# A change to a kernel

A Trainium2 kernel in raw Bass. Each change is traced through the code before it is run; then its result is given, and at the end why.

## The kernel

This version passes the check below. Lines that stand in the diff are not repeated here, as marked.

~~~python
from contextlib import ExitStack
import concourse.bass as bass
from concourse import mybir
F32 = mybir.dt.float32
F32R = mybir.dt.float32r
I32 = mybir.dt.int32
ACT = mybir.ActivationFunctionType
ALU = mybir.AluOpType
P = 128
BATCH, D = 2048, 128
NT = 26
# ... lines 12 to 18 stand in the diff
KP = ROWS_HOT // KT
NH, NC = len(HOT), len(COLD)
TILES = 2
# ... lines 22 to 28 stand in the diff
GG = 4
STEPS = GT // GG
GM = (J - 1) * NS + NV
HALF = KT // 2
HALVES = 2 * NH
H1, H2 = 512, 256
M1, M2 = H1 // P, H2 // P
NPAIR = NV * (NV - 1) // 2
TURNS = (NV - 1) // 2
ODD = [(n, m) for m in range(1, NV, 2) for n in range(m)]
EVEN = [(n, m) for m in range(2, NV, 2) for n in range(m)]
UP = 64
REST_ODD, REST_EVEN = len(ODD) - P, len(EVEN) - P
K3 = UP + REST_EVEN
ZW = P + K3
ZK = 3
ZROWS = (P, P, K3, P)
# ... lines 46 to 56 stand in the diff
    return D + a * NV - a * (a + 1) // 2 + b - a - 1
def zt_blocks(i):
    low, high = i * i, i * (i + 1)
    out = [(0, 0, 2 * i + 1, low)]
    here = min(max(P - high, 0), 2 * i + 2)
    if here:
        out.append((1, 0, here, high))
    if here < 2 * i + 2:
        out.append((1, here, 2 * i + 2, high + here + UP))
    return out
def dlrm_kernel(nc, idx, ids_rows, dense_t, hot_tables, cold_tables, w1_pairs, w1_dense, b1, w2, b2, w3, out):
    ctx = ExitStack()
    with ctx:
        def sb(name, shape, dt=F32):
            return ctx.enter_context(nc.sbuf_tensor(name, shape, dt))
        def sem(name):
            return ctx.enter_context(nc.semaphore(name))
        ident = sb("ident", [P, P])
        ones = sb("ones", [P, 1])
        row_no_i = sb("row_no_i", [P, KT], I32)
        row_no = sb("row_no", [P, KT])
        idx_sb = sb("idx_sb", [P, 2, TILES, NC], I32)
        ids_b = sb("ids_b", [P, 2, CHUNK], I32)
        tab_hi = sb("tab_hi", [P, NH, KT, D], F32R)
        tab_lo = sb("tab_lo", [P, NH, KT, D], F32R)
        onehot = sb("onehot", [P, 2, HALF, CHUNK], F32R)
        rows = sb("rows", [P, TILES, NC, D])
        X = sb("X", [P, 2, TILES * P * NS])
# ... lines 85 to 91 stand in the diff
        w1_lo = sb("w1_lo", [P, ZK + 1, H1], F32R)
        w2_hi = sb("w2_hi", [P, M1, H2], F32R)
        w2_lo = sb("w2_lo", [P, M1, H2], F32R)
        w3_sb = sb("w3_sb", [P, M2])
        b1_sb = sb("b1_sb", [P, M1])
        b2_sb = sb("b2_sb", [P, M2])
        h1_f = sb("h1_f", [P, 2, CHUNK])
        h1_hi = sb("h1_hi", [P, M1, CHUNK], F32R)
# ... lines 100 to 112 stand in the diff
            k = 2 * (item - ZK - 1)
            return w2_part[:, k:k + 2, :].rearrange("p k n -> p (k n)")
        ps_ids = ctx.enter_context(nc.psum_tensor("ps_ids", [P, 2, CHUNK], F32))
        ps_hot = ctx.enter_context(nc.psum_tensor("ps_hot", [P, 512], F32))
        ps_xt = ctx.enter_context(nc.psum_tensor("ps_xt", [P, 2, 512], F32))
        ps_g = ctx.enter_context(nc.psum_tensor("ps_g", [P, 2, 512], F32))
        ps_m = ctx.enter_context(nc.psum_tensor("ps_m", [P, 2, 512], F32))
# ... lines 120 to 133 stand in the diff
        blanks_ready = sem("blanks_ready")
        iota_ready = sem("iota_ready")
        row_no_ready = sem("row_no_ready")
        hot_hi_ready = sem("hot_hi_ready")
        hot_ready = sem("hot_ready")
        wd_ready = sem("wd_ready")
        w_hi_ready = sem("w_hi_ready")
        w_ready = sem("w_ready")
        onehot_ready = sem("onehot_ready")
        onehot_used = sem("onehot_used")
        hot_in_x = sem("hot_in_x")
        dense_in_x = sem("dense_in_x")
        xt_done = sem("xt_done")
        xt_in_x = sem("xt_in_x")
        gram_done = sem("gram_done")
        gram_in_g = sem("gram_in_g")
        tri_done = sem("tri_done")
        zt_dve = sem("zt_dve")
        zt_act = sem("zt_act")
        z_done = sem("z_done")
        z_hi_ready = sem("z_hi_ready")
        z_ready = sem("z_ready")
        zd_ready = sem("zd_ready")
        h1_done = sem("h1_done")
        h1_f_ready = sem("h1_f_ready")
        h1_hi_ready = sem("h1_hi_ready")
        h1_ready = sem("h1_ready")
        h2_done = sem("h2_done")
        h2_ready = sem("h2_ready")
        hw_first = sem("hw_first")
        hw_ready = sem("hw_ready")
        y_done = sem("y_done")
        y_ready = sem("y_ready")
        stored = sem("stored")
        block = ctx.enter_context(nc.Block())
        def all_chunks(eng, chunk):
            chunk(0, 0, 0)
            with eng.Fori(0, CHUNKS // 2 - 1) as i:
# ... lines 172 to 181 stand in the diff
            return (ps_m[:, 1, :], ps_m[:, 0, :], ps_xt[:, 1, :], ps_xt[:, 0, :])[i]
        def pack_triangle(copy, i):
            for o, turn in enumerate(TRI[i]):
                for upper, n0, n1, col in zt_blocks(turn):
                    half = slice(UP * upper, UP * upper + GROUPS)
                    last = copy(Zt[half, :, col:col + n1 - n0],
                                tri_bank(i)[half, o * P:(o + 1) * P]
                                .rearrange("p (j n) -> p j n", j=J)[:, :, n0:n1])
            return last
        def z_parts(i, z):
            ps = ps_m[:, MLP_BANK["z", i], :].rearrange("p (j u g) -> p u j g", j=J, u=2)
            zz = z[:, :, :].rearrange("p k (j g) -> p k j g", j=J)
            if i == 0:
                return [(zz[:, upper, :, :], ps[:, upper, :, :]) for upper in range(2)]
            return [(zz[0:REST_ODD, 2, :, :], ps[0:REST_ODD, 0, :, :]), (zz[UP:K3, 2, :, :], ps[UP:K3, 1, :, :])]
        def load_w(eng, item):
            if item == 0:
                eng.dma_start(h1_stage, w1_dense[0:P, :]).then_inc(w_loaded[item], 16)
                eng.dma_start(h2_stage, w1_dense[P:2 * P, :]).then_inc(w_loaded[item], 16)
            elif item <= ZK:
                eng.dma_start(w_raw[item], w1_pairs[(item - 1) * P:item * P, :]).then_inc(w_loaded[item], 16)
            else:
                k = 2 * (item - ZK - 1)
                eng.dma_start(w_raw[item].rearrange("p (k n) -> p k n", k=2),
                              w2[k * P:(k + 2) * P, :].rearrange("(k p) n -> p k n", p=P)
                              ).then_inc(w_loaded[item], 16)
        @block.sync
        def _(sp):
            def load_idx(c, x):
# ... lines 211 to 228 stand in the diff
                         ).then_inc(small_loaded, 16)
            sp.dma_start(b2_sb[:, :], b2.rearrange("(k p) -> p k", p=P), allow_slow_non_contiguous=True
                         ).then_inc(small_loaded, 16)
            def chunk(c, x, n):
                if not is_last(c):
# ... lines 234 to 251 stand in the diff
        def _(pool):
            pool.iota(row_no_i[:, :], pattern=[[1, KT]], base=0, channel_multiplier=KT).then_inc(iota_ready, 1)
            pool.memset(ident[:, :], 0.0).then_inc(ident_zero, 1)
            pool.wait_ge(ident_zero, 1)
            pool.affine_select(out=ident[:, :], in_=ident[:, :], compare_op=ALU.not_equal, fill=1.0,
                               base=0, pattern=[[-1, P]], channel_multiplier=1).then_inc(ident_ready, 1)
            def chunk(c, x, n):
                for t in range(TILES):
                    for q in range(NC):
                        wait = q % GB == 0 and not is_first(c)
                        if wait:
                            pool.wait_ge(xt_done, TB * (TILES * (c - 1) + t) + q // GB + 1)
                        if q == 0:
                            pool.wait_ge(idx_loaded[x][t], 16 * (n + 1))
                        if wait:
                            pool.sem_inc(slots_free, 1)
                        pool.indirect_dma_start(rows[:, t, q, :], None, cold_tables[q],
                                                bass.IndirectOffsetOnAxis(ap=idx_sb[:, x, t, q:q + 1], axis=0)
                                                ).then_inc(gathered[t][q // GB], 16)
            all_chunks(pool, chunk)
        @block.tensor
        def _(pe):
            def hot_step(c, half):
                q, part = half // 2, half % 2
# ... lines 276 to 295 stand in the diff
                if b == 0:
                    pe.wait_ge(hot_in_x, NH * (c + 1))
                    pe.wait_ge(dense_in_x, TILES * (c + 1))
                    pe.wait_ge(xt_in_x, TB * (k + 1))
                if not (is_first(c) and t == 0 and b < 2):
                    pe.wait_ge(gram_in_g, STEPS * k + b - 1)
                for i in range(GG):
                    s0 = (GG * b + i) * J
                    four = x_tile(x, t)[:, s0:s0 + J, :]
                    last = nc.tensor.matmul(ps_g[0:GM, b % 2, i * J * NM:(i + 1) * J * NM],
                                            four.rearrange("p j n -> p (j n)")[:, 0:GM], four[:, :, 1:NV],
                                            start=True, stop=True)
                last.then_inc(gram_done, 1)
            def triangle(c):
                pe.wait_ge(gram_in_g, STEPS * TILES * (c + 1))
                for i, turns in enumerate(TRI):
                    if i < 2 and not is_first(c):
                        pe.wait_ge((h2_ready, y_ready)[i], (M2, 1)[i] * c)
                    elif i >= 2:
                        pe.wait_ge(xt_in_x, TB * (TILES * (c + 1) + (not is_last(c))) + i - 3)
                    for o, turn in enumerate(turns):
                        two = G[0:GM, 2 * turn:2 * turn + 2, :].rearrange("p m g -> p (m g)")
                        last = nc.tensor.transpose(tri_bank(i)[:, o * P:o * P + GM], two, ident[0:GM, 0:GM])
                    last.then_inc(tri_done, 1)
            def three_passes(acc, w_hi, w_lo, x_hi, x_lo, start, stop):
                nc.tensor.matmul(acc, w_hi, x_hi, start=start, stop=False)
                nc.tensor.matmul(acc, w_hi, x_lo, start=False, stop=False)
                return nc.tensor.matmul(acc, w_lo, x_hi, start=False, stop=stop)
            def mlp_item(u, what, i):
                bank = MLP_BANK[what, i]
                acc = ps_m[:, bank, 0:CHUNK]
                cols = slice(i * P, (i + 1) * P)
                if what == "z":
                    pe.wait_ge(zt_dve, 2 * (u + 1))
                    pe.wait_ge(zt_act, 2 * (u + 1))
                    width = (P, K3)[i]
                    for j in range(J):
                        last = nc.tensor.transpose(ps_m[0:width, bank, j * P:(j + 1) * P],
                                                   Zt[:, j, P * i:P * i + width], ident[:, :])
                    last.then_inc(z_done, 1)
                elif what == "h1":
                    if i == 0:
                        pe.wait_ge(zd_ready, u + 1)
                        pe.wait_ge(z_ready, 2 * u + 1)
                    if i >= 2:
                        pe.wait_ge(h1_f_ready, M1 * u + i - 1)
                    for k in (ZK, 0, 1, 2):
                        r = ZROWS[k]
                        if i == 0 and k == 2:
                            pe.wait_ge(z_ready, 2 * u + 2)
                        last = three_passes(acc, w1_hi[0:r, k, cols], w1_lo[0:r, k, cols], z_hi[0:r, k, :],
                                            z_lo[0:r, k, :], k == ZK, k == ZK - 1)
                    last.then_inc(h1_done, 1)
                elif what == "h2":
                    for k in range(M1):
                        if i == 0 and k in (0, M1 - 1):
                            pe.wait_ge(h1_ready, M1 * u + max(k, M1 - 2) + 1)
                        last = three_passes(acc, w2_hi[:, k, cols], w2_lo[:, k, cols], h1_hi[:, k, :],
                                            h1_lo[:, k, :], k == 0, k == M1 - 1)
                    last.then_inc(h2_done, 1)
                else:
                    pe.wait_ge(hw_ready, u + 1)
                    nc.tensor.matmul(ps_m[0:1, bank, 0:CHUNK], ones[:, :], hw[:, :],
                                     start=True, stop=True).then_inc(y_done, 1)
            def chunk(c, x, n):
                for s in range(TILES * STEPS):
                    t, b = divmod(s, STEPS)
                    gram_step(c, x, t, b)
                    if b in TURN_AT:
                        if t < TILES - 1:
                            turn_step(c, t + 1, TURN_AT[b])
                        elif not is_last(c):
# ... lines 368 to 398 stand in the diff
                                       ).then_inc(dense_in_x, 1)
                nc.scalar.copy(X[:, x, :].rearrange("p (s n) -> p s n", n=NS)[:, :, 1 + q],
# ... lines 401 to 409 stand in the diff
                for j in range(J):
                    rows_j = slice(NS * j, min(NS * (j + 1), GM))
                    last = nc.scalar.copy(
                        G[rows_j, :, g0:g0 + GG],
# ... lines 414 to 426 stand in the diff
                elif what == "h1":
                    act.wait_ge(h1_done, M1 * u + i + 1)
                    if i >= 2:
                        act.wait_ge(h1_ready, M1 * u + i - 1)
                    nc.scalar.activation(h1_f[:, i % 2, :], ps_m[:, bank, 0:CHUNK], ACT.Relu,
                                         bias=b1_sb[:, i:i + 1]).then_inc(h1_f_ready, 1)
                    act.wait_ge(h1_f_ready, M1 * u + i + 1)
                    nc.scalar.copy(h1_hi[:, i, :], h1_f[:, i % 2, :]).then_inc(h1_hi_ready, 1)
                elif what == "h2":
                    act.wait_ge(h2_done, M2 * u + i + 1)
                    nc.scalar.activation(h2[:, i, :], ps_m[:, bank, 0:CHUNK], ACT.Relu,
                                         bias=b2_sb[:, i:i + 1]).then_inc(h2_ready, 1)
            def store(u):
                act.wait_ge(y_ready, u + 1)
                act.dma_start(out[bass.ds(u * CHUNK, CHUNK), :].rearrange("s o -> o s"), y_sb[0:1, :]
                              ).then_inc(stored, 16)
            def w_item(i):
                if i == 0:
                    act.wait_ge(wd_ready, 1)
# ... lines 446 to 458 stand in the diff
                for s in range(TILES * STEPS):
                    t, b = divmod(s, STEPS)
                    gram_evac(c, t, b)
                    if b in TURN_AT:
                        if t < TILES - 1:
                            turn_evac(c, x, t + 1, TURN_AT[b])
# ... lines 465 to 477 stand in the diff
            act.wait_ge(iota_ready, 1)
            nc.scalar.copy(row_no[:, :], row_no_i[:, :]).then_inc(row_no_ready, 1)
            for q in range(NH):
                act.dma_start(hot_raw[0:KP, q, :], hot_tables[q].rearrange("(p k) d -> p (k d)", k=KT)
                              ).then_inc(hot_loaded[q], 16)
            def hot_hi(q):
                act.wait_ge(hot_loaded[q], 16)
                nc.scalar.copy(tab_hi[0:KP, q, :, :].rearrange("p k d -> p (k d)"), hot_raw[0:KP, q, :]
                               ).then_inc(hot_hi_ready, 1)
            hot_hi(0)
            hot_hi(1)
            for q in range(NH):
                if q + 2 < NH:
                    hot_hi(q + 2)
                hot_evac(0, 0, q)
# ... lines 493 to 502 stand in the diff
            def onehot_columns(ids, part):
                for k in range(HALF):
                    kk = part * HALF + k
# ... lines 506 to 525 stand in the diff
                    last.then_inc(z_ready, 1)
                elif what == "h1":
                    dve.wait_ge(h1_hi_ready, M1 * u + i + 1)
                    nc.vector.tensor_tensor(h1_lo[:, i, :], h1_f[:, i % 2, :], h1_hi[:, i, :],
                                            ALU.subtract).then_inc(h1_ready, 1)
# ... lines 531 to 536 stand in the diff
                        dve.wait_ge(hw_first, u + 1)
                        nc.vector.scalar_tensor_tensor(hw[:, :], h2[:, i, :], w3_sb[:, i:i + 1], hw[:, :],
# ... lines 539 to 545 stand in the diff
                    dve.wait_ge(w_loaded[i], 32)
                    nc.vector.tensor_tensor(w_raw[0], w_raw[0], h2_stage, ALU.add).then_inc(wd_ready, 1)
                    dve.wait_ge(wd_ready, 1)
# ... lines 549 to 587 stand in the diff
                                        ALU.subtract).then_inc(hot_ready, 1)
            dve.wait_ge(hot_ready, NH)
            dve.wait_ge(onehot_ready, HALVES)
            clear_blanks(1)
            dve.wait_ge(small_loaded, 48)
# ... lines 593 to 599 stand in the diff
    from concourse.bass_utils import run_bass_kernel_spmd
    a = {n: np.asarray(v) for n, v in inputs.items()}
    ids = a["ids"].reshape(CHUNKS, J, TILES, GT, NT)
    idx = np.ascontiguousarray(ids[..., list(COLD)].transpose(3, 1, 0, 2, 4)).reshape(P, CHUNKS * TILES, NC)
    ids_rows = np.ascontiguousarray(ids[..., list(HOT)].transpose(0, 4, 2, 3, 1)).reshape(CHUNKS, NH, CHUNK)
    w1 = a["W_top1"]
    w1_pairs = np.zeros((ZK * P, H1), w1.dtype)
    w1_pairs[0:P] = w1[[w1_row(p) for p in ODD[:P]]]
    w1_pairs[P:2 * P] = w1[[w1_row(p) for p in EVEN[:P]]]
    w1_pairs[2 * P:2 * P + REST_ODD] = w1[[w1_row(p) for p in ODD[P:]]]
    w1_pairs[2 * P + UP:2 * P + K3] = w1[[w1_row(p) for p in EVEN[P:]]]
    arrays = {
        "idx": idx,
        "ids_rows": ids_rows,
        "dense_t": np.ascontiguousarray(a["r_dense_proj"].T),
        "w1_pairs": w1_pairs,
        "w1_dense": np.ascontiguousarray(np.concatenate([w1[0:D], w1[D + NPAIR:]])),
        "b1": a["b_top1"], "w2": a["W_top2"], "b2": a["b_top2"], "w3": a["W_top3"],
    }
    for t in HOT + COLD:
        arrays[f"tbl_{t}"] = a[f"tbl_{t}"]
    nc = bacc.Bacc("TRN2", target_bir_lowering=False, num_devices=1)
    ap = {n: nc.dram_tensor(n, v.shape, mybir.dt.from_np(v.dtype), kind="ExternalInput").ap()
          for n, v in arrays.items()}
    out = nc.dram_tensor("out", (BATCH, 1), F32, kind="ExternalOutput").ap()
    dlrm_kernel(nc, ap["idx"], ap["ids_rows"], ap["dense_t"], [ap[f"tbl_{t}"] for t in HOT],
                [ap[f"tbl_{t}"] for t in COLD], ap["w1_pairs"], ap["w1_dense"], ap["b1"], ap["w2"], ap["b2"],
                ap["w3"], out)
    r = run_bass_kernel_spmd(nc, [arrays], core_ids=[0])
    return r.results[0]["out"]
~~~

## The check

Each version is built for the chip and then run in the instruction-level simulator with its race detector on. The run must end, and the outputs must be finite and agree with the reference within bounds. A version can fail by a data race, a semaphore race, a deadlock, NaN or inf, wrong values, a read of memory that it has not written, or a refusal by the build. The simulator fills memory that was never written with NaN and refuses most reads of bytes that still belong to an earlier tile.

## Change 1, to the kernel above

~~~diff
--- before.py
+++ after.py
@@ -12,7 +12,7 @@
 NV = NT + 1
 NM = NV - 1
 NS = 32
-HOT = (3, 8, 10, 12, 14, 15)
+HOT = (3, 8, 10, 12, 14, 15, 21)
 COLD = tuple(t for t in range(NT) if t not in HOT)
 ROWS_HOT = 1000
 KT = 8
@@ -22,7 +22,7 @@
 CHUNK = TILES * P
 CHUNKS = BATCH // CHUNK
 GB = 4
-TB = NC // GB
+TB = -(-NC // GB)
 J = 4
 GROUPS = CHUNK // J
 GT = GROUPS // TILES
@@ -46,11 +46,12 @@
 TRI = (range(0, 4), range(4, 7), range(7, 10), range(10, 13))
 SLOTS = (0,) + tuple(1 + t for t in HOT) + tuple(1 + t for t in COLD)
 TURN_AT = {STEPS - TB + b: b for b in range(TB)}
-HOT_AT = {s: h for h, s in enumerate(s for s in range(2 * STEPS) if s % 4)}
+HOT_AT = {s: h for h, s in enumerate(s for s in range(2 * STEPS) if s % 8)}
 MLP_ITEMS = [("z", 0), ("z", 1), ("h1", 0), ("h1", 1), ("h1", 2), ("h1", 3), ("h2", 0), ("h2", 1), ("y", 0)]
-MLP_AT = dict(zip((1, 2, 4, 5, 7, 8, 10, 11, 13), MLP_ITEMS))
+MLP_AT = (1, 2, 4, 5, 7, 8, 10, 11, 13)
+MLP_AT_END = (1, 2, 3, 4, 4, 5, 5, 6, 6)
 W_ITEMS = 6
-W_AT = dict(zip((1, 3, 6, 9, 11, 13), range(W_ITEMS)))
+W_AT = dict(zip((1, 3, 5, 8, 10, 12), range(W_ITEMS)))
 MLP_BANK = {item: n % 2 for n, item in enumerate(MLP_ITEMS)}
 def w1_row(pair):
     a, b = sorted((SLOTS[pair[0]], SLOTS[pair[1]]))
@@ -85,7 +86,6 @@
         G = sb("G", [P, NM, GROUPS])
         Zt = sb("Zt", [P, J, ZW])
         dense_x = sb("dense_x", [P, CHUNK])
-        dense_m = sb("dense_m", [P, CHUNK])
         z_hi = sb("z_hi", [P, ZK + 1, CHUNK], F32R)
         z_lo = sb("z_lo", [P, ZK + 1, CHUNK], F32R)
         w1_hi = sb("w1_hi", [P, ZK + 1, H1], F32R)
@@ -100,13 +100,15 @@
         h1_lo = sb("h1_lo", [P, M1, CHUNK], F32R)
         h2 = sb("h2", [P, M2, CHUNK])
         hw = sb("hw", [P, CHUNK])
-        y_sb = sb("y_sb", [1, CHUNK])
-        w_stage = sb("w_stage", [P, 2, H1])
+        y_sb = hw
         hot_raw = X[:, 1, 0:NH * KT * D].rearrange("p (q n) -> p q n", q=NH)
-        ids_first = X[:, 1, NH * KT * D:NH * KT * D + NH * CHUNK].bitcast(I32).rearrange("p (q s) -> p q s", q=NH)
+        ids_first_x = X[:, 1, NH * KT * D:(NH + 1) * KT * D].bitcast(I32).rearrange("p (q s) -> p q s", s=CHUNK)
+        ids_first_g = G[:, :, :].rearrange("p m g -> p (m g)")[:, 0:(NH - 4) * CHUNK].bitcast(I32).rearrange(
+            "p (q s) -> p q s", s=CHUNK)
         h1_stage = h1_f[:, :, :].rearrange("p k s -> p (k s)")
         h2_stage = h2[:, :, :].rearrange("p k s -> p (k s)")
-        w_raw = (h1_stage, w_stage[:, 0, :], w_stage[:, 1, :], h1_stage, h2_stage, w_stage[:, 0, :])
+        zt_stage = Zt[:, :, :].rearrange("p j z -> p (j z)")[:, 0:H1]
+        w_raw = (h1_stage, zt_stage, h1_stage, h2_stage, zt_stage, h1_stage)
         def w_place(w1_part, w2_part, item):
             if item <= ZK:
                 return w1_part[:, (ZK, 0, 1, 2)[item], :]
@@ -120,14 +122,13 @@
         idx_loaded = [[sem(f"idx_loaded_{x}_{t}") for t in range(TILES)] for x in range(2)]
         gathered = [[sem(f"gathered_{t}_{b}") for b in range(TB)] for t in range(TILES)]
         slots_free = sem("slots_free")
-        ids_first_loaded = [sem(f"ids_first_loaded_{h}") for h in range(2)]
+        ids_first_loaded = [sem(f"ids_first_loaded_{h}") for h in range(3)]
         ids_loaded = [sem(f"ids_loaded_{h}") for h in range(2)]
         ids_used = sem("ids_used")
         hot_loaded = [sem(f"hot_loaded_{q}") for q in range(NH)]
         w_loaded = [sem(f"w_loaded_{i}") for i in range(W_ITEMS)]
         small_loaded = sem("small_loaded")
         dense_x_loaded = sem("dense_x_loaded")
-        dense_m_loaded = sem("dense_m_loaded")
         ident_zero = sem("ident_zero")
         ident_ready = sem("ident_ready")
         ones_ready = sem("ones_ready")
@@ -172,10 +173,21 @@
                 chunk(2 * i + 1, 1, i)
                 chunk(2 * i + 2, 0, i + 1)
             chunk(CHUNKS - 1, 1, CHUNKS // 2 - 1)
+        def mlp_items(c, s):
+            if is_first(c):
+                return []
+            return [item for item, at in zip(MLP_ITEMS, MLP_AT_END if is_last(c) else MLP_AT) if at == s]
         def is_first(c):
             return isinstance(c, int) and c == 0
         def is_last(c):
             return isinstance(c, int) and c == CHUNKS - 1
+        def ids_slot(x, n, q):
+            before = NH * x + q
+            return before % 2, NH * n + before // 2 + 1
+        def dense_of(x):
+            return X[:, x, :].rearrange("p (g j n) -> p j g n", j=J, n=NS)[:, :, :, 0]
+        def split_samples(a):
+            return a.rearrange("p (j g) -> p j g", j=J)
         def x_tile(x, t):
             return X[:, x, t * P * NS:(t + 1) * P * NS].rearrange("p (s n) -> p s n", n=NS)
         def tri_bank(i):
@@ -211,18 +223,18 @@
                 for t in range(TILES):
                     sp.dma_start(idx_sb[:, x, t, :], idx[:, bass.ds(TILES * c + t, 1), :].rearrange("p o q -> p (o q)")
                                  ).then_inc(idx_loaded[x][t], 16)
-            def load_dense(dst, loaded, c):
-                sp.dma_start(dst[:, :], dense_t[:, bass.ds(c * CHUNK, CHUNK)]).then_inc(loaded, 16)
+            def load_dense(c):
+                sp.dma_start(dense_x[:, :], dense_t[:, bass.ds(c * CHUNK, CHUNK)]).then_inc(dense_x_loaded, 16)
             sp.sem_inc(stored, 16)
             load_idx(0, 0)
-            for q0, q1 in ((0, 1), (1, NH)):
-                sp.dma_start(ids_first[0:KP, q0:q1, :], ids_rows[0:1, q0:q1, :].broadcast_to([KP, q1 - q0, CHUNK])
-                             ).then_inc(ids_first_loaded[q0], 16)
-            load_dense(dense_x, dense_x_loaded, 0)
+            for part, (dst, q0, q1) in enumerate(((ids_first_x[0:KP, 0:1, :], 0, 1), (ids_first_x[0:KP, 1:4, :], 1, 4),
+                                                  (ids_first_g[0:KP, :, :], 4, NH))):
+                sp.dma_start(dst, ids_rows[0:1, q0:q1, :].broadcast_to([KP, q1 - q0, CHUNK])
+                             ).then_inc(ids_first_loaded[part], 16)
+            load_dense(0)
             sp.wait_ge(hot_loaded[NH - 1], 16)
             load_w(sp, 0)
             load_w(sp, 1)
-            load_w(sp, 2)
             sp.dma_start(w3_sb[:, :], w3.rearrange("(k p) o -> p (k o)", p=P), allow_slow_non_contiguous=True
                          ).then_inc(small_loaded, 16)
             sp.dma_start(b1_sb[:, :], b1.rearrange("(k p) -> p k", p=P), allow_slow_non_contiguous=True
@@ -234,18 +246,16 @@
                     for q in range(NH):
                         if not (is_first(c) and q < 2):
                             sp.wait_ge(ids_used, NH * c + q - 1)
-                        sp.dma_start(ids_b[0:KP, q % 2:q % 2 + 1, :],
+                        slot, _ = ids_slot(x, n, q)
+                        sp.dma_start(ids_b[0:KP, slot:slot + 1, :],
                                      ids_rows[bass.ds(c + 1, 1), q:q + 1, :].broadcast_to([KP, 1, CHUNK])
-                                     ).then_inc(ids_loaded[q % 2], 16)
+                                     ).then_inc(ids_loaded[slot], 16)
                         if q == 1:
                             if not is_first(c):
                                 sp.wait_ge(xt_done, TB * TILES * c)
                             load_idx(c + 1, 1 - x)
                             sp.wait_ge(dense_in_x, TILES * (c + 1))
-                            load_dense(dense_x, dense_x_loaded, c + 1)
-                if not is_first(c):
-                    sp.wait_ge(zd_ready, c)
-                load_dense(dense_m, dense_m_loaded, c)
+                            load_dense(c + 1)
             all_chunks(sp, chunk)
             sp.wait_ge(stored, 16 * (CHUNKS + 1))
         @block.gpsimd
@@ -276,20 +286,23 @@
                 pe.wait_ge(onehot_ready, HALVES * c + half + 1)
                 if part == 0 and not (is_first(c) and q == 0):
                     pe.wait_ge(hot_in_x, NH * c + q)
-                for k in range(HALF):
-                    for w in (tab_hi, tab_lo):
+                for w in (tab_hi, tab_lo):
+                    if is_first(c) and part == 0:
+                        pe.wait_ge(hot_hi_ready if w is tab_hi else hot_ready, q + 1)
+                    for k in range(HALF):
                         last = nc.tensor.matmul(ps_hot[:, 0:CHUNK], w[0:KP, q, part * HALF + k, :],
                                                 onehot[0:KP, part, k, :],
                                                 start=(part == 0 and k == 0 and w is tab_hi),
                                                 stop=(part == 1 and k == HALF - 1 and w is tab_lo))
                 last.then_inc(onehot_used, 1)
             def turn_step(c, t, b):
-                pe.wait_ge(gathered[t][b], 16 * GB * (c + 1))
+                tables = range(GB * b, min(GB * (b + 1), NC))
+                pe.wait_ge(gathered[t][b], 16 * len(tables) * (c + 1))
                 if not (is_first(c) and TB * t + b < 2):
                     pe.wait_ge(xt_in_x, TB * (TILES * c + t) + b - 1)
-                for i in range(GB):
+                for i, q in enumerate(tables):
                     last = nc.tensor.transpose(ps_xt[:, (TB * t + b) % 2, i * P:(i + 1) * P],
-                                               rows[:, t, GB * b + i, :], ident[:, :])
+                                               rows[:, t, q, :], ident[:, :])
                 last.then_inc(xt_done, 1)
             def gram_step(c, x, t, b):
                 k = TILES * c + t
@@ -368,31 +381,32 @@
                             turn_step(c + 1, 0, TURN_AT[b])
                     if s in HOT_AT and not is_last(c):
                         hot_step(c + 1, HOT_AT[s])
-                    if s in MLP_AT and not is_first(c):
-                        mlp_item(c - 1, *MLP_AT[s])
+                    for item in mlp_items(c, s):
+                        mlp_item(c - 1, *item)
                 triangle(c)
                 if is_first(c):
                     pe.wait_ge(w_ready, W_ITEMS)
                     pe.wait_ge(ones_ready, 1)
                     pe.wait_ge(blanks_ready, 5)
             for q in range(NH):
-                pe.wait_ge(hot_ready, q + 1)
                 hot_step(0, 2 * q)
                 hot_step(0, 2 * q + 1)
                 if q == 0:
                     pe.wait_ge(ident_ready, 1)
                 if q < TB:
                     turn_step(0, 0, q)
-            pe.wait_ge(blanks_ready, 4)
+            pe.wait_ge(blanks_ready, 3)
             all_chunks(pe, chunk)
             for item in MLP_ITEMS:
                 mlp_item(CHUNKS - 1, *item)
         @block.scalar
         def _(act):
-            def hot_evac(c, x, q):
+            def hot_evac(c, x, q, body=None):
                 act.wait_ge(onehot_used, HALVES * c + 2 * q + 2)
                 if q == 0:
                     act.wait_ge(dense_x_loaded, 16 * (c + 1))
+                    if body is not None and not is_first(body):
+                        act.wait_ge(zd_ready, body)
                     for t in range(TILES):
                         nc.scalar.copy(x_tile(x, t)[:, :, 0].rearrange("p (g j) -> p g j", j=J),
                                        dense_x[:, :].rearrange("p (j g) -> p g j", j=J)[:, GT * t:GT * (t + 1), :]
@@ -401,9 +415,10 @@
                                ps_hot[:, 0:CHUNK]).then_inc(hot_in_x, 1)
             def turn_evac(c, x, t, b):
                 act.wait_ge(xt_done, TB * (TILES * c + t) + b + 1)
-                n0 = 1 + NH + GB * b
-                nc.scalar.copy(x_tile(x, t)[:, :, n0:n0 + GB],
-                               ps_xt[:, (TB * t + b) % 2, :].rearrange("p (n s) -> p s n", n=GB)).then_inc(xt_in_x, 1)
+                n0, n = 1 + NH + GB * b, min(GB, NC - GB * b)
+                nc.scalar.copy(x_tile(x, t)[:, :, n0:n0 + n],
+                               ps_xt[:, (TB * t + b) % 2, 0:n * P].rearrange("p (n s) -> p s n", n=n)
+                               ).then_inc(xt_in_x, 1)
             def gram_evac(c, t, b):
                 act.wait_ge(gram_done, STEPS * (TILES * c + t) + b + 1)
                 g0 = GT * t + GG * b
@@ -414,13 +429,12 @@
                         ps_g[rows_j, b % 2, 0:GG * J * NM]
                         .rearrange("p (i m) -> p m i", i=GG)[:, NM * j:NM * (j + 1), :])
                 last.then_inc(gram_in_g, 1)
-            def mlp_item(u, what, i):
+            def mlp_item(u, x, what, i):
                 bank = MLP_BANK[what, i]
                 if what == "z":
                     act.wait_ge(z_done, 2 * u + i + 1)
                     if i == 0:
-                        act.wait_ge(dense_m_loaded, 16 * (u + 1))
-                        nc.scalar.copy(z_hi[:, ZK, :], dense_m[:, :]).then_inc(z_hi_ready, 1)
+                        nc.scalar.copy(split_samples(z_hi[:, ZK, :]), dense_of(x)).then_inc(z_hi_ready, 1)
                     for dst, src in z_parts(i, z_hi):
                         last = nc.scalar.copy(dst, src)
                     last.then_inc(z_hi_ready, 1)
@@ -446,13 +460,10 @@
                 else:
                     act.wait_ge(w_loaded[i], 16)
                 nc.scalar.copy(w_place(w1_hi, w2_hi, i), w_raw[i]).then_inc(w_hi_ready, 1)
-                if i == 1:
-                    act.wait_ge(w_ready, 1)
-                    load_w(act, 3)
-                    load_w(act, 4)
-                elif i == 2:
-                    act.wait_ge(w_ready, 2)
-                    load_w(act, 5)
+                if i in (1, 2, 3):
+                    act.wait_ge(w_ready, i)
+                    for later in ((2, 3), (4,), (5,))[i - 1]:
+                        load_w(act, later)
             def chunk(c, x, n):
                 if not is_first(c):
                     act.wait_ge(tri_done, len(TRI) * c)
@@ -465,13 +476,15 @@
                         elif not is_last(c):
                             turn_evac(c + 1, 1 - x, 0, TURN_AT[b])
                     if s in HOT_AT and HOT_AT[s] % 2 == 1 and not is_last(c):
-                        hot_evac(c + 1, 1 - x, HOT_AT[s] // 2)
+                        hot_evac(c + 1, 1 - x, HOT_AT[s] // 2, c)
                     if s in W_AT and is_first(c):
                         w_item(W_AT[s])
-                    if s in MLP_AT and not is_first(c):
-                        mlp_item(c - 1, *MLP_AT[s])
+                    for item in mlp_items(c, s):
+                        mlp_item(c - 1, 1 - x, *item)
                 if not is_first(c):
                     store(c - 1)
+                else:
+                    act.wait_ge(blanks_ready, 5)
                 for i in (1, 3):
                     act.wait_ge(tri_done, len(TRI) * c + i + 1)
                     pack_triangle(nc.scalar.copy, i).then_inc(zt_act, 1)
@@ -493,10 +506,9 @@
                 if q < TB:
                     turn_evac(0, 0, 0, q)
             act.wait_ge(small_loaded, 48)
-            act.wait_ge(blanks_ready, 4)
             all_chunks(act, chunk)
             for item in MLP_ITEMS:
-                mlp_item(CHUNKS - 1, *item)
+                mlp_item(CHUNKS - 1, 1, *item)
             store(CHUNKS - 1)
         @block.vector
         def _(dve):
@@ -506,20 +518,21 @@
                     last = nc.vector.tensor_scalar(onehot[0:KP, part, k, :], ids, row_no[0:KP, kk:kk + 1], None,
                                                    ALU.is_equal)
                 last.then_inc(onehot_ready, 1)
-            def make_onehot(c, half):
+            def make_onehot(c, x, n, half):
                 q, part = half // 2, half % 2
+                slot, count = ids_slot(x, n, q)
                 if part == 0:
-                    dve.wait_ge(ids_loaded[q % 2], 16 * (NH // 2 * (c - 1) + q // 2 + 1))
-                    nc.vector.tensor_copy(ps_ids[0:KP, q % 2, :], ids_b[0:KP, q % 2, :]).then_inc(ids_used, 1)
+                    dve.wait_ge(ids_loaded[slot], 16 * count)
+                    nc.vector.tensor_copy(ps_ids[0:KP, slot, :], ids_b[0:KP, slot, :]).then_inc(ids_used, 1)
                     dve.wait_ge(ids_used, NH * (c - 1) + q + 1)
                 dve.wait_ge(onehot_used, HALVES * c + half - 1)
-                onehot_columns(ps_ids[0:KP, q % 2, :], part)
-            def mlp_item(u, what, i):
+                onehot_columns(ps_ids[0:KP, slot, :], part)
+            def mlp_item(u, x, what, i):
                 if what == "z":
                     if i == 0:
                         dve.wait_ge(z_hi_ready, 3 * u + 1)
-                        nc.vector.tensor_tensor(z_lo[:, ZK, :], dense_m[:, :], z_hi[:, ZK, :],
-                                                ALU.subtract).then_inc(zd_ready, 1)
+                        nc.vector.tensor_tensor(split_samples(z_lo[:, ZK, :]), dense_of(x),
+                                                split_samples(z_hi[:, ZK, :]), ALU.subtract).then_inc(zd_ready, 1)
                     dve.wait_ge(z_hi_ready, 3 * u + 2 + i)
                     for (lo, src), (hi, _) in zip(z_parts(i, z_lo), z_parts(i, z_hi)):
                         last = nc.vector.tensor_tensor(lo, src, hi, ALU.subtract)
@@ -531,6 +544,7 @@
                 elif what == "h2":
                     dve.wait_ge(h2_ready, M2 * u + i + 1)
                     if i == 0:
+                        dve.wait_ge(stored, 16 * (u + 1))
                         nc.vector.tensor_scalar(hw[:, :], h2[:, 0, :], w3_sb[:, 0:1], None, ALU.mult
                                                 ).then_inc(hw_first, 1)
                     else:
@@ -539,7 +553,6 @@
                                                        ALU.mult, ALU.add).then_inc(hw_ready, 1)
                 else:
                     dve.wait_ge(y_done, u + 1)
-                    dve.wait_ge(stored, 16 * (u + 1))
                     nc.vector.tensor_copy(y_sb[0:1, :], ps_m[0:1, MLP_BANK["y", 0], 0:CHUNK]).then_inc(y_ready, 1)
             def w_item(i):
                 if i == 0:
@@ -549,39 +562,42 @@
                 dve.wait_ge(w_hi_ready, i + 1)
                 nc.vector.tensor_tensor(w_place(w1_lo, w2_lo, i), w_raw[i], w_place(w1_hi, w2_hi, i),
                                         ALU.subtract).then_inc(w_ready, 1)
+                if i == W_ITEMS - 1:
+                    dve.wait_ge(w_ready, W_ITEMS)
+                    nc.vector.memset(Zt[:, :, :], 0.0).then_inc(blanks_ready, 1)
+                    dve.wait_ge(blanks_ready, 5)
             def pack(c):
                 for i in (0, 2):
                     dve.wait_ge(tri_done, len(TRI) * c + i + 1)
                     pack_triangle(nc.vector.tensor_copy, i).then_inc(zt_dve, 1)
             def chunk(c, x, n):
                 if not is_last(c):
-                    make_onehot(c + 1, 0)
-                    make_onehot(c + 1, 1)
+                    make_onehot(c + 1, x, n, 0)
+                    make_onehot(c + 1, x, n, 1)
                 if not is_first(c):
                     pack(c - 1)
                 for s in range(TILES * STEPS):
                     if HOT_AT.get(s + 2, 0) >= 2 and not is_last(c):
-                        make_onehot(c + 1, HOT_AT[s + 2])
+                        make_onehot(c + 1, x, n, HOT_AT[s + 2])
                     if s in W_AT and is_first(c):
                         w_item(W_AT[s])
-                    if s in MLP_AT and not is_first(c):
-                        mlp_item(c - 1, *MLP_AT[s])
+                    for item in mlp_items(c, s):
+                        mlp_item(c - 1, 1 - x, *item)
             def clear_blanks(x):
                 nc.vector.memset(X[:, x, :].rearrange("p (s n) -> p s n", n=NS)[:, :, NV:NS], 0.0
                                  ).then_inc(blanks_ready, 1)
             nc.vector.memset(ones[:, :], 1.0).then_inc(ones_ready, 1)
             nc.vector.memset(z_hi[0:K3, 2, :].bitcast(F32), 0.0).then_inc(blanks_ready, 1)
             nc.vector.memset(z_lo[0:K3, 2, :].bitcast(F32), 0.0).then_inc(blanks_ready, 1)
-            nc.vector.memset(Zt[:, :, :], 0.0).then_inc(blanks_ready, 1)
             clear_blanks(0)
             dve.wait_ge(row_no_ready, 1)
             for q in range(NH):
                 for part in range(2):
-                    if q < 2 and part == 0:
-                        dve.wait_ge(ids_first_loaded[q], 16)
+                    if q in (0, 1, 4) and part == 0:
+                        dve.wait_ge(ids_first_loaded[(0, 1, 4).index(q)], 16)
                     if q > 0:
                         dve.wait_ge(onehot_used, 2 * q + part - 1)
-                    onehot_columns(ids_first[0:KP, q, :], part)
+                    onehot_columns((ids_first_x[0:KP, q, :] if q < 4 else ids_first_g[0:KP, q - 4, :]), part)
                 dve.wait_ge(hot_hi_ready, q + 1)
                 nc.vector.tensor_tensor(tab_lo[0:KP, q, :, :].rearrange("p k d -> p (k d)"), hot_raw[0:KP, q, :],
                                         tab_hi[0:KP, q, :, :].rearrange("p k d -> p (k d)"),
@@ -593,7 +609,7 @@
             all_chunks(dve, chunk)
             pack(CHUNKS - 1)
             for item in MLP_ITEMS:
-                mlp_item(CHUNKS - 1, *item)
+                mlp_item(CHUNKS - 1, 1, *item)
 def kernel(**inputs):
     import numpy as np
     import concourse.bacc as bacc
~~~

### Trace

1. Hunks in order.
 - HOT gains 21. So NH=7, NC=19, HALVES=14.
 - TB rounds up to 5. HOT_AT drops s=0 and 8; MLP_AT becomes a tuple beside MLP_AT_END; W_AT moves.
 - `dense_m`, `y_sb` and `w_stage` go. `y_sb = hw`; first ids sit in X and G; weight stages use Zt.
 - Semaphores: three `ids_first_loaded`, no `dense_m_loaded`.
 - Helpers `mlp_items`, `ids_slot`, `dense_of`, `split_samples`.
 - SP: ids slots, dense loads, fewer weight loads.
 - PE: hot passes hi then lo, short turns, blanks count 3.
 - ACT: `zd_ready` wait, short evacuation, dense from X, three load points, blanks wait moved.
 - DVE: slots, dense from X, `stored` wait moved to h2, Zt memset after the last weight.

2. Space, in bytes per partition. ident, ones and both row_no: 580. idx 304, ids_b 2048, tab_hi+tab_lo 57344, onehot 8192, rows 19456, X 65536, G 6656. K3=118 and ZW=246, so Zt is 3936. dense_x 1024, z pair 8192, w1 pair 16384, w2 pair 8192, small vectors 32, h1_f 2048, h1 pair 8192, h2 2048, hw 1024. The sum is 211188. The Trainium skill's SBUF page leaves about 208 KiB, 212992, after descriptor scratch. Some 1800 bytes remain, enough for rounding of the few small tensors. PSUM stays at 8 banks.

3. Do the aliases stay inside their tensors? hot_raw takes X[:,1] columns 0..7167. `ids_first_x` takes 7168..8191, four blocks of 256. `ids_first_g` takes 768 of G's 1664 columns. zt_stage takes 512 of 984.

4. Could G be overwritten before DVE has read ids 4 to 6 there? `gram_step(0)` waits `hot_in_x` 7. The seventh comes after `onehot_used` 14, hence after `onehot_ready` 14, which follows DVE's last read. X[:,1] is first overwritten by `hot_evac(1,1,0)`, at `onehot_used` 16, after DVE has entered chunk 0. `clear_blanks(1)` waits hot_ready 7 and onehot_ready 14. Ordered.

5. Prologue cycle? For q=0 DVE makes both halves, then tab_lo. PE half 0 runs its hi pass at hot_hi_ready 1 and its lo pass at hot_ready 1. DVE q=1 part 0 waits onehot_used 1 and part 1 waits 2; neither needs a half of q=1. ACT has issued hot_hi(q+2) before hot_evac(q). The accumulation starts at part 0, k=0, hi and stops at part 1, k=3, lo. No cycle.

6. HOT_AT maps keys 1..7 to halves 0..6 and 9..15 to 7..13: all 14. DVE makes 0 and 1 first, then 2..6 at s=1..5 and 7..13 at s=7..13. Half 9 at s=9 needs eight halves used, up to half 7, which PE runs at s=9 before its MLP item. Half 2 at s=1 needs half 0, used by PE at s=1. PE half 2 at s=3 needs hot_in_x from ACT's s=2. Each wait points back.

7. ids slots. Load ordinal is L=7c+q with c=2n+x. `before = NH * x + q` gives parity (7x+q)%2, and the count 7n+before//2+1 is the ordinal within that slot. At c=1, q=0: slot 1, count 4; chunk 0 used slot 1 for q=1,3,5, three loads. At c=2, q=0: slot 0, count 8; seven earlier ones are q=0,2,4,6 then 1,3,5. The SP wait `NH * c + q - 1` demands that load L-2 has been consumed before its slot is refilled. Chunk 7 loads nothing. The odd NH is handled.

8. Short turn: b=4 has tables 16..18. Three gathers give 48 per chunk, and `16 * len(tables) * (c + 1)` matches. Columns 0:384 split into n=3, landing in X columns 24..26. Every written bank column read was transposed. TB is still 5, so bank parity and the triangle waits are unchanged.

9. Weight stages. Item 0 uses h1 and h2, item 1 Zt, loaded by SP. ACT at i=1 waits w_ready 1, then loads 2 (h1) and 3 (h2): the DVE add and subtract have ended. At i=2, w_ready 2 frees Zt for item 4. At i=3, w_ready 3 frees h1 for item 5. DVE reaches items 0,1,2 at s=1,3,5; ACT needs them at s=3,5,8. Each w_ready follows w_hi_ready, so ACT's read is covered too.

10. Who zeroes Zt before packing, now that the early memset is gone? DVE memsets after w_ready 6, making blanks_ready 5: z_hi, z_lo, X0, X1, Zt. ACT's first pack waits for 5, DVE waits for its own 5, PE waits for 5 before z. PE's earlier count of 3 covers X0, all by one in-order engine. ACT's removed wait also covered z_hi's memset; ACT first writes z_hi in chunk 1, after 5.

11. Dense from X. X stores sample g*4+j; `dense_of` yields (j,g), matching z's "(j g)". In chunk c, z of u=c-1 reads X[1-x] at s=1; hot_evac(c+1) overwrites column 0 at s=2. ACT's read and DVE's are both closed by `act.wait_ge(zd_ready, body)` with body=c=u+1, since DVE's subtract waits for the z_hi_ready that ACT's copy raises. DVE reaches that subtract after half 2, which needs only PE's half 0 at s=1, so no cycle forms. Final use is u=7 with x=1, in a buffer nothing refills. DVE's two SBUF inputs both start at partition 0.

12. `y_sb = hw`. DVE writes row 0 after y_done, so PE has read hw. The next hw write waits stored 16*(u+1): u=0 is met by SP's initial 16; u needs store(u-1), issued at ACT's end of chunk u. For u=7 store(6) precedes the final items. One store is in flight at a time, since y_ready for the next lies behind that wait.

13. Last chunk: items at s=1,2,3,4,4,5,5,6,6. At s=4 PE's h1 2 waits the first h1_f, made at s=3. At s=5 h2 0 waits h1_ready 4, made by ACT and DVE at s=5 from PE's h1 3. At s=6 y waits hw_ready from h2 1. All engines list items in one order, and gram, turn work at each s comes first on PE and ACT. Banks alternate by the unchanged MLP_BANK with the same waits.

14. SP dropped the `zd_ready` wait with dense_m; dense_x refills still wait dense_in_x. Whether table 21 has 1000 rows is not printed.

15. No fault was found. The riskiest new access is the dense column of X, read by DVE for u while ACT will refill it; `act.wait_ge(zd_ready, body)` closes it. The tight space sum and the unseen table size are the residual doubts. A pass is expected.

Verdict before the run: it passes the check (chance of passing: 85 in 100).

### Result

The version passed the check.

## Why change 1 passed

A near version failed with a data race:

~~~text
RaceCondition: Single-core race (core 0)
WRITE(ids_b) without proper synchronization with prior op WRITE(ids_b) that updates ids_loaded_0 to 64, but this WRITE only waited on ids_loaded_0 >= 48. Both are SDMA packets (numbered per (queue, engine) ring, over the whole run, in the order their producers registered them): prior is packets on HWDGE queue of SP (qSPDynamicHW) engines 0,1,2,3,4 (#21 on engine 0); current is packets on HWDGE queue of SP (qSPDynamicHW) engines 0,1,2,3,4 (#22 on engine 0): same ring (engine 0), but no packet from #21 up to (not including) #22 carries DMB or WB, and a bit on the later packet itself orders nothi [cut]
[cut]
~~~

From that version to this one:

~~~diff
--- before.py
+++ after.py
@@ -182,4 +182,7 @@
         def is_last(c):
             return isinstance(c, int) and c == CHUNKS - 1
+        def ids_slot(x, n, q):
+            before = NH * x + q
+            return before % 2, NH * n + before // 2 + 1
         def dense_of(x):
             return X[:, x, :].rearrange("p (g j n) -> p j g n", j=J, n=NS)[:, :, :, 0]
@@ -244,7 +247,8 @@
                         if not (is_first(c) and q < 2):
                             sp.wait_ge(ids_used, NH * c + q - 1)
-                        sp.dma_start(ids_b[0:KP, q % 2:q % 2 + 1, :],
+                        slot, _ = ids_slot(x, n, q)
+                        sp.dma_start(ids_b[0:KP, slot:slot + 1, :],
                                      ids_rows[bass.ds(c + 1, 1), q:q + 1, :].broadcast_to([KP, 1, CHUNK])
-                                     ).then_inc(ids_loaded[q % 2], 16)
+                                     ).then_inc(ids_loaded[slot], 16)
                         if q == 1:
                             if not is_first(c):
@@ -515,12 +519,13 @@
                                                    ALU.is_equal)
                 last.then_inc(onehot_ready, 1)
-            def make_onehot(c, half):
+            def make_onehot(c, x, n, half):
                 q, part = half // 2, half % 2
+                slot, count = ids_slot(x, n, q)
                 if part == 0:
-                    dve.wait_ge(ids_loaded[q % 2], 16 * (NH // 2 * (c - 1) + q // 2 + 1))
-                    nc.vector.tensor_copy(ps_ids[0:KP, q % 2, :], ids_b[0:KP, q % 2, :]).then_inc(ids_used, 1)
+                    dve.wait_ge(ids_loaded[slot], 16 * count)
+                    nc.vector.tensor_copy(ps_ids[0:KP, slot, :], ids_b[0:KP, slot, :]).then_inc(ids_used, 1)
                     dve.wait_ge(ids_used, NH * (c - 1) + q + 1)
                 dve.wait_ge(onehot_used, HALVES * c + half - 1)
-                onehot_columns(ps_ids[0:KP, q % 2, :], part)
+                onehot_columns(ps_ids[0:KP, slot, :], part)
             def mlp_item(u, x, what, i):
                 if what == "z":
@@ -568,11 +573,11 @@
             def chunk(c, x, n):
                 if not is_last(c):
-                    make_onehot(c + 1, 0)
-                    make_onehot(c + 1, 1)
+                    make_onehot(c + 1, x, n, 0)
+                    make_onehot(c + 1, x, n, 1)
                 if not is_first(c):
                     pack(c - 1)
                 for s in range(TILES * STEPS):
                     if HOT_AT.get(s + 2, 0) >= 2 and not is_last(c):
-                        make_onehot(c + 1, HOT_AT[s + 2])
+                        make_onehot(c + 1, x, n, HOT_AT[s + 2])
                     if s in W_AT and is_first(c):
                         w_item(W_AT[s])
~~~

The easiest place to break was the two-slot ring `ids_b`, once `NH` became the odd number 7. In the near version the slot was `q % 2`. So `q=6` of one chunk and `q=0` of the next, consecutive loads, both went to slot 0.

SP's guard `sp.wait_ge(ids_used, NH * c + q - 1)` is only 6 at `c=1, q=0`. It proves that loads 0 to 5 were consumed, not load 6. The last slot-0 load consumed by then is `q=4`, the third, at 48. The unwaited one is `q=6`, the fourth, at 64. These are the message's 48 and 64. The message does not name `q`, but the counts fix the pair: only `q=6` in chunk 0 takes `ids_loaded_0` to 64, and the next write to slot 0 is `c=1, q=0`.

Now `before % 2` with `before = NH * x + q` carries the parity across chunks. Load L shares its slot with load L-2, which the same wait covers. The count `NH * n + before // 2 + 1` follows: slot 1, fourth load at `c=1, q=0`. With six hot tables, `q % 2` alternated by itself.

The deciding rule is the message's write-after-write check. The Trainium skill's DMA page agrees: two DMAs on one queue are not ordered, and only the completion semaphore orders them. Neither version was run on a chip.

The trace in hindsight. The forecast was right. Step 7 decided it: it numbered the loads through the chunks, found slot 1 with count 4 at `c=1, q=0` and slot 0 with count 8 at `c=2, q=0`, and matched both to the guard on load L-2. Recounting gives the same values, and the near version's message fits that guard. Two details are wrong, and neither changes the verdict. Step 4 says that X[:,1] is first overwritten by `hot_evac(1,1,0)`, but `clear_blanks(1)` writes its blank columns earlier: DVE issues it before it makes the halves that `onehot_used` 16 needs. The step's waits for it are right. Step 6 speaks of an MLP item of PE at s=9, but neither `MLP_AT` nor `MLP_AT_END` has an item there. The byte sum of 211188 also recounts correctly, and the pass settles the doubt about space for this build. Step 14 rested on a fact not printed, the row count of table 21; the pass shows no fault from it in this check.

To carry over. When the count of loads per iteration that feed a two-slot buffer turns odd, number the loads across iterations and check that the slot, the wait count and the reuse guard all use that running number.
